# A change to a kernel

A Trainium2 kernel in raw Bass. Each change is traced through the code before it is run; then its result is given, and at the end why.

## The inputs

From the reference program:

~~~python
kernel_name = 'mk_adaln_ffn_d1_seqx_r8_919c57'
~~~

The reference program's inputs, by name, type and shape:

~~~text
x: float32 [16, 128, 128]
fside_Bx1x1024x16_0: float32 [16, 1, 128, 16]
cond_1024: float32 [16, 128]
L0_cond_W: float32 [128, 128]
L0_cond_fc_bias: float32 [128]
L0_ffn_gate_w: float32 [16, 128]
L0_ffn_up_w: float32 [16, 512, 128]
L0_ffn_up_b: float32 [16, 512]
L0_ffn_gw: float32 [16, 512, 128]
L0_ffn_gb: float32 [16, 512]
L0_ffn_down_w: float32 [16, 128, 512]
L0_ffn_down_b: float32 [16, 128]
L0_ffn_sh_gate_w: float32 [256, 128]
L0_ffn_sh_up_w: float32 [256, 128]
L0_ffn_sh_down_w: float32 [128, 256]
~~~

## The kernel

This version passes the check below.

~~~python
from contextlib import ExitStack
import concourse.bass as bass
from concourse import mybir
ALU = mybir.AluOpType
ACT = mybir.ActivationFunctionType
AX_X = mybir.AxisListType.X
F32 = mybir.dt.float32
BF16 = mybir.dt.bfloat16
I32 = mybir.dt.int32
P = 128
B = 16
T = B * P
R = 16
E = 16
CAP = T * 2 // E
CT = CAP // P
F = 512
FC = F // P
SH = 256
SC = SH // P
K = P // E
CH = T // K
HB = CH // P
ROW = P + E
UPPER = [4.0 ** (6 - n) for n in range(7)]
LOWER = [4.0 ** (7 - n) / 65536 for n in range(8)]
STEPS = len(UPPER) + len(LOWER)
C_WT, C_COND, C_FCB = 0, 128, 144
C_FIRST = C_FCB + 1
C_GATE, C_ID, C_J, C_UNIT = C_FIRST, C_FIRST + 240, C_FIRST + 368, C_FIRST + 369
C_NEXT = C_UNIT + 3 * STEPS
C_N = C_NEXT + 3 * STEPS
WARM = 8
IN_STEPS, OUT_STEPS = range(0, 14), range(2, STEPS)
SLOTS = B - len(OUT_STEPS)
GATE_AT = P - E
B_ONES, B_HALF, B_LOW, B_IOTA = 0, P, 2 * P, 3 * P
B_BLK = B_IOTA + P * B
B_N = B_BLK + E * B
S_G, S_U, S_D = 0, SH, 2 * SH
S_N = 3 * SH
G_G, G_U, G_GB, G_UB = 0, F, 2 * F, 2 * F + FC
G_N = 2 * F + 2 * FC
def moe_program(nc, xT, fsT, cf, cb, shw, wgu, wd, down_b, out):
    ctx = ExitStack()
    with ctx:
        def sb(name, shape, dt=F32):
            return ctx.enter_context(nc.sbuf_tensor(name, shape, dt))
        def sem(name):
            return ctx.enter_context(nc.semaphore(name))
        table = nc.dram_tensor("h_and_scores", (T, ROW), F32, kind="Internal").ap()
        xT_sb = sb("xT_sb", [P, B, P])
        fsT_sb = sb("fsT_sb", [R, B, P])
        cf_sb = sb("cf_sb", [P, C_N])
        cb_sb = sb("cb_sb", [P, B_N], BF16)
        sh_sb = sb("sh_sb", [P, S_N])
        db_sb = sb("db_sb", [P, E, P])
        wgu_sb = [sb(f"wgu{i}", [P, G_N]) for i in range(2)]
        wd_sb = [sb(f"wd{i}", [P, FC, P]) for i in range(2)]
        biasT = sb("biasT", [P, B])
        weff = sb("weff", [P, B, P])
        hT = sb("hT", [P, T])
        hrow = sb("hrow", [P, B, ROW])
        score = sb("score", [P, CH])
        cand = sb("cand", [P, 3])
        place = sb("place", [P, 1])
        place4 = sb("place4", [P, 1])
        passed = sb("passed", [P, 3])
        coarse = sb("coarse", [P, CH], mybir.dt.uint16)
        fine = sb("fine", [P, CH])
        signs = sb("signs", [P, CH])
        low_half = sb("low_half", [P, CH])
        hits = sb("hits", [P, 2, CH], BF16)
        cnt = sb("cnt", [P, 3], BF16)
        warm = sb("warm", [P, P], BF16)
        spare = sb("spare", [P, 2])
        rank_cnt = sb("rank_cnt", [P, 3], BF16)
        above = sb("above", [P, CH])
        equal = sb("equal", [P, CH])
        zeros = sb("zeros", [P, CH])
        ranks = sb("ranks", [P, 2, CH])
        slot = sb("slot", [P, CH])
        second = sb("second", [P, E, B])
        row_of = sb("row_of", [P, E, B], BF16)
        parts = sb("parts", [P, 2, E, B], BF16)
        sh_silu = [sb(f"sh_silu{i}", [P, SH]) for i in range(2)]
        sh_up = [sb(f"sh_up{i}", [P, SH]) for i in range(2)]
        sh_act = [sb(f"sh_act{i}", [P, SH]) for i in range(2)]
        first = sb("first", [P, B, P])
        onehot = [sb(f"onehot{i}", [P, P, B], BF16) for i in range(2)]
        parts_of = [sb(f"parts_of{i}", [P, CT, 4, B], BF16) for i in range(2)]
        idx_all = sb("idx_all", [P, E, CT], I32)
        idx_g = [sb(f"idx_g{i}", [P, CT], I32) for i in range(2)]
        idx_s = [sb(f"idx_s{i}", [P, CT], I32) for i in range(2)]
        rows = [sb(f"rows{i}", [P, CT, ROW]) for i in range(2)]
        weight = sb("weight", [P, E, CT])
        xinT = [sb(f"xinT{i}", [P, CAP]) for i in range(2)]
        silu = sb("silu", [P, FC, CAP])
        act_sb = [sb(f"act{i}", [P, FC, CAP]) for i in range(2)]
        y_raw = sb("y_raw", [P, CT, P])
        y_sb = [sb(f"y{i}", [P, CT, P]) for i in range(2)]
        bank = [ctx.enter_context(nc.psum_tensor(f"bank{i}", [P, 512], F32)) for i in range(8)]
        WT = cf_sb[:, C_WT:C_WT + P]
        ident = cf_sb[:, C_ID:C_ID + P]
        token = cf_sb[:, C_J:C_J + 1]
        ones = cb_sb[:, B_ONES:B_ONES + P]
        half = cb_sb[:, B_HALF:B_HALF + P]
        halves = score[:].bitcast(mybir.dt.uint16).rearrange("p (c two) -> p c two", two=2)
        lower = cb_sb[:, B_LOW:B_LOW + P]
        iota = cb_sb[:, B_IOTA:B_IOTA + P * B].rearrange("p (m b) -> p m b", b=B)
        block_at = cb_sb[:, B_BLK:B_BLK + E * B].rearrange("p (e b) -> p e b", b=B)
        ld_fs, ld_wt, ld_cf, ld_cb, warm_ready = (
            sem("ld_fs"), sem("ld_wt"), sem("ld_cf"), sem("ld_cb"), sem("warm_ready"))
        ld_x = [sem(f"ld_x{g}") for g in range(4)]
        ld_sh, ld_db = sem("ld_sh"), sem("ld_db")
        ld_wgu = [sem(f"ld_wgu{i}") for i in range(2)]
        ld_wd = [sem(f"ld_wd{i}") for i in range(2)]
        bias_ready, lowrank_ready, weff_ready = sem("bias_ready"), sem("lowrank_ready"), sem("weff_ready")
        y_ready, h_ready, hrow_T, hrow_ready = sem("y_ready"), sem("h_ready"), sem("hrow_T"), sem("hrow_ready")
        logits_ready, score_ready, scoreT, hscore_ready = (
            sem("logits_ready"), sem("score_ready"), sem("scoreT"), sem("hscore_ready"))
        counted, counted_act, summed, cand_ready, fine_ready, low_ready, coarse_ready = (
            sem("counted"), sem("counted_act"), sem("summed"), sem("cand_ready"), sem("fine_ready"), sem("low_ready"),
            sem("coarse_ready"))
        sh_gu, sh_up_ready, sh_act_ready, sh_down, first_ready = (
            sem("sh_gu"), sem("sh_up_ready"), sem("sh_act_ready"), sem("sh_down"), sem("first_ready"))
        rank_counted, offs_ready, slot_ready, slotT, chain = (
            sem("rank_counted"), sem("offs_ready"), sem("slot_ready"), sem("slotT"), sem("chain"))
        parts_ready, pool_turn, second_ready = sem("parts_ready"), sem("pool_turn"), sem("second_ready")
        table_done = [sem(f"table_done{i}") for i in range(2)]
        first_done = [sem(f"first_done{i}") for i in range(2)]
        onehot_ready, idx_summed, idx_ready = sem("onehot_ready"), sem("idx_summed"), sem("idx_ready")
        gathered = [sem(f"gathered{i}") for i in range(2)]
        scattered = [sem(f"scattered{i}") for i in range(2)]
        xin_T, xin_ready = sem("xin_T"), sem("xin_ready")
        gu_ready, silu_ready, act_ready = sem("gu_ready"), sem("silu_ready"), sem("act_ready")
        down_ready, y_read, y_done = sem("down_ready"), sem("y_read"), sem("y_done")
        def loads(s, e):
            return e // 2 * s + s
        UNROLL = 4
        TURNS = (E - 4) // UNROLL
        sh_bank = [bank[1], bank[7]]
        def shared_behind(n, finish, start):
            if n in OUT_STEPS:
                finish(OUT_STEPS.index(n))
            if n in IN_STEPS:
                start(IN_STEPS.index(n))
        def shared_slot(n, finish, start):
            if len(OUT_STEPS) + n < B:
                finish(len(OUT_STEPS) + n)
            if len(IN_STEPS) + n < B:
                start(len(IN_STEPS) + n)
        block = ctx.enter_context(nc.Block())
        @block.sync
        def _(sp):
            sp.dma_start(fsT_sb[:], fsT).then_inc(ld_fs, 16)
            for g in range(4):
                sp.dma_start(xT_sb[:, 4 * g:4 * g + 4, :], xT[:, 4 * g:4 * g + 4, :]).then_inc(ld_x[g], 16)
            sp.dma_start(cf_sb[:, C_FIRST:], cf[:, C_FIRST:]).then_inc(ld_cf, 16)
            sp.dma_start(cb_sb[:], cb).then_inc(ld_cb, 16)
            sp.dma_start(sh_sb[:], shw).then_inc(ld_sh, 16)
            for e in range(2):
                sp.dma_start(wgu_sb[e][:], wgu[e]).then_inc(ld_wgu[e], 16)
                sp.dma_start(wd_sb[e][:], wd[e]).then_inc(ld_wd[e], 16)
            sp.dma_start(db_sb[:], down_b.partition_broadcast(P)).then_inc(ld_db, 16)
            sp.wait_ge(hrow_ready, 4)
            sp.wait_ge(hscore_ready, 1)
            trows = table.rearrange("(b p) c -> p b c", p=P)
            for n in range(2):
                sp.dma_start(trows[:, 8 * n:8 * n + 8, :], hrow[:, 8 * n:8 * n + 8, :]).then_inc(table_done[n], 16)
            orows = out.rearrange("b p c -> p b c")
            for n in range(2):
                sp.wait_ge(first_ready, 8 * n + 8)
                sp.dma_start(orows[:, 8 * n:8 * n + 8, :], first[:, 8 * n:8 * n + 8, :]).then_inc(first_done[n], 16)
            def load_gu(e, p):
                sp.wait_ge(act_ready, e * FC - FC)
                sp.dma_start(wgu_sb[p][:], wgu[bass.ds(e, 1)].rearrange("o p c -> (o p) c")).then_inc(ld_wgu[p], 16)
            def load_d(e, p):
                sp.wait_ge(down_ready, e - 1)
                sp.dma_start(wd_sb[p][:], wd[bass.ds(e, 1)].rearrange("o p c d -> (o p) c d")).then_inc(ld_wd[p], 16)
            with sp.Fori(0, (E - 2) // 2) as i:
                for u in range(2):
                    load_gu(i * 2 + (2 + u), u)
                    load_d(i * 2 + (2 + u), u)
            for s in scattered:
                sp.wait_ge(s, 16 * CT * E // 2)
        @block.tensor
        def _(pe):
            def keep_warm(n, to=bank[7]):
                for _ in range(n):
                    pe.matmul(to[:, :], nc.const_aps.tensor(1.0, [P, P], BF16),
                              nc.const_aps.tensor(1.0, [P, 512], BF16), start=True, stop=True)
            keep_warm(WARM)
            def low_rank(g):
                for n in range(4):
                    f = fsT_sb[:, 4 * g + n, :]
                    mm = pe.matmul(bank[g][:, n * P:(n + 1) * P], f, f, start=True, stop=True)
                mm.then_inc(lowrank_ready, 1)
                keep_warm(1)
            def project(g):
                pe.wait_ge(weff_ready, g + 1)
                pe.wait_ge(ld_x[g], 16)
                for n in range(4):
                    mm = pe.matmul(bank[4 + g][:, n * P:(n + 1) * P], weff[:, 4 * g + n, :],
                                   xT_sb[:, 4 * g + n, :], start=True, stop=True)
                mm.then_inc(y_ready, 1)
            def logits(g):
                for k in range(g * 4 // HB, (g + 1) * 4 // HB):
                    pe.wait_ge(h_ready, max(HB * (k + 1), 4))
                    at = C_GATE + GATE_AT - E * k
                    mm = pe.matmul(bank[4][:, 0:CH], cf_sb[:, at:at + P], hT[:, k * CH:(k + 1) * CH],
                                   start=(k == 0), stop=(k == K - 1))
                if g == 3:
                    mm.then_inc(logits_ready, 1)
            def h_rows(g):
                for b in range(4 * g, 4 * g + 4):
                    tr = pe.transpose(bank[g][:, b % 4 * P:(b % 4 + 1) * P], hT[:, b * P:(b + 1) * P], ident)
                tr.then_inc(hrow_T, 1)
            pe.wait_ge(ld_fs, 16)
            low_rank(0)
            low_rank(1)
            project(0)
            low_rank(2)
            project(1)
            low_rank(3)
            project(2)
            pe.wait_ge(ld_cf, 16)
            logits(0)
            project(3)
            h_rows(0)
            logits(1)
            h_rows(1)
            logits(2)
            logits(3)
            h_rows(2)
            h_rows(3)
            def shared_in(t):
                if t > 1:
                    pe.wait_ge(sh_up_ready, t - 1)
                for c in range(2 * SC):
                    mm = pe.matmul(sh_bank[t % 2][:, c * P:(c + 1) * P], sh_sb[:, c * P:(c + 1) * P],
                                   hT[:, t * P:(t + 1) * P], start=True, stop=True)
                mm.then_inc(sh_gu, 1)
            def shared_out(t):
                if t:
                    pe.wait_ge(first_ready, t)
                pe.matmul(bank[2][:, 0:P], xT_sb[:, t, :], ident, start=True, stop=False)
                pe.wait_ge(sh_act_ready, t + 1)
                for c in range(SC):
                    mm = pe.matmul(bank[2][:, 0:P], sh_act[t % 2][:, c * P:(c + 1) * P],
                                   sh_sb[:, S_D + c * P:S_D + (c + 1) * P], start=False, stop=(c == SC - 1))
                mm.then_inc(sh_down, 1)
            def sum_counts(n):
                pe.wait_ge(counted, n + 1)
                pe.matmul(bank[0][:, 0:2], ones, cnt[:, 0:2], start=True, stop=True)
                pe.wait_ge(counted_act, n + 1)
                pe.matmul(bank[0][:, 2:3], half, cnt[:, 2:3], start=True, stop=True).then_inc(summed, 1)
            pe.wait_ge(ld_cb, 16)
            pe.wait_ge(ld_sh, 16)
            pe.wait_ge(hrow_ready, 3)
            keep_warm(4)
            pe.wait_ge(score_ready, 1)
            for h in range(HB):
                tr = pe.transpose(bank[5][:, h * P:(h + 1) * P], score[:, h * P:(h + 1) * P], ident)
            tr.then_inc(scoreT, 1)
            keep_warm(5)
            for n in range(STEPS):
                sum_counts(n)
                shared_behind(n, shared_out, shared_in)
            slot_n = iter(range(SLOTS))
            def shared_next():
                shared_slot(next(slot_n), shared_out, shared_in)
            pe.wait_ge(rank_counted, 1)
            pe.matmul(bank[0][:, 8:10], lower, rank_cnt[:, 1:3], start=True, stop=False)
            pe.matmul(bank[0][:, 8:10], ones, rank_cnt[:, 0:2], start=False, stop=True).then_inc(offs_ready, 1)
            shared_next()
            pe.wait_ge(slot_ready, 1)
            for h in range(HB):
                tr = pe.transpose(bank[3][:, h * P:(h + 1) * P], slot[:, h * P:(h + 1) * P], ident)
            tr.then_inc(slotT, 1)
            keep_warm(6, bank[6])
            def sum_indices(e, p, ahead):
                pe.wait_ge(onehot_ready, e + 1)
                if ahead:
                    pe.wait_ge(idx_ready, e)
                for b in range(B):
                    mm = pe.matmul(bank[0][:, 0:4 * CT], onehot[p][:, :, b],
                                   parts_of[p][:, :, :, b].rearrange("p n q -> p (n q)"),
                                   start=(b == 0), stop=(b == B - 1))
                mm.then_inc(idx_summed, 1)
            def transpose_rows(e, p, ahead):
                pe.wait_ge(gathered[p], loads(16 * CT, e))
                if ahead:
                    pe.wait_ge(xin_ready, e)
                for c in range(CT):
                    tr = pe.transpose(bank[3][:, c * P:(c + 1) * P], rows[p][:, c, 0:P], ident)
                tr.then_inc(xin_T, 1)
            def gate_up(e, p, ahead):
                pe.wait_ge(xin_ready, e + 1)
                pe.wait_ge(ld_wgu[p], loads(16, e))
                for f in range(FC):
                    if ahead:
                        pe.wait_ge(act_ready, e * FC + (f + 1 - FC))
                    pe.matmul(bank[4 + f][:, 0:CAP], wgu_sb[p][:, G_G + f * P:G_G + (f + 1) * P], xinT[p][:],
                              start=True, stop=True)
                    pe.matmul(bank[4 + f][:, CAP:2 * CAP], wgu_sb[p][:, G_U + f * P:G_U + (f + 1) * P],
                              xinT[p][:], start=True, stop=True).then_inc(gu_ready, 1)
            def down(e, p, ahead):
                pe.wait_ge(act_ready, e * FC + FC)
                pe.wait_ge(ld_wd[p], loads(16, e))
                if ahead:
                    pe.wait_ge(y_read, e)
                for c in range(CT):
                    for f in range(FC):
                        mm = pe.matmul(bank[2][:, c * P:(c + 1) * P], act_sb[p][:, f, c * P:(c + 1) * P],
                                       wd_sb[p][:, f, :], start=(f == 0), stop=(f == FC - 1))
                mm.then_inc(down_ready, 1)
            def expert(e, p):
                transpose_rows(e + 1, 1 - p, True)
                gate_up(e, p, True)
                sum_indices(e + 3, 1 - p, True)
                down(e - 1, 1 - p, True)
            sum_indices(0, 0, False)
            shared_next()
            keep_warm(2, bank[6])
            sum_indices(1, 1, True)
            shared_next()
            keep_warm(4, bank[6])
            sum_indices(2, 0, True)
            keep_warm(4, bank[6])
            transpose_rows(0, 0, False)
            pe.wait_ge(sh_up_ready, B)
            gate_up(0, 0, False)
            transpose_rows(1, 1, True)
            sum_indices(3, 1, True)
            pe.wait_ge(first_ready, B)
            with pe.Fori(0, TURNS) as i:
                for u in range(UNROLL):
                    expert(i * UNROLL + (1 + u), (1 + u) % 2)
            for e in range(E - 3, E):
                if e + 1 < E:
                    transpose_rows(e + 1, 1 - e % 2, True)
                gate_up(e, e % 2, True)
                down(e - 1, 1 - e % 2, True)
            down(E - 1, 1, True)
        @block.scalar
        def _(act):
            act.dma_start(cf_sb[:, 0:C_FIRST], cf[:, 0:C_FIRST]).then_inc(ld_wt, 16)
            act.wait_ge(warm_ready, 1)
            act.activation(spare[:, 0:1], warm[:, 0:1], ACT.Gelu)
            act.wait_ge(bias_ready, 1)
            for b in range(B):
                if b % 4 == 0:
                    act.wait_ge(y_ready, b // 4 + 1)
                act.activation(hT[:, b * P:(b + 1) * P], bank[4 + b // 4][:, b % 4 * P:(b % 4 + 1) * P],
                               ACT.Gelu, bias=biasT[:, b:b + 1]).then_inc(h_ready, 1)
            act.wait_ge(logits_ready, 1)
            act.activation(score[:], bank[4][:, 0:CH], ACT.Sigmoid).then_inc(score_ready, 1)
            act.wait_ge(score_ready, 1)
            def second_part():
                act.wait_ge(second_ready, 1)
                act.activation(parts[:, 0], second[:], ACT.Copy, scale=token).then_inc(parts_ready, 1)
            def count_third(n):
                act.wait_ge(cand_ready, n + 1)
                if n:
                    act.wait_ge(summed, n)
                if n == 1:
                    act.wait_ge(coarse_ready, 1)
                if n == len(UPPER):
                    act.wait_ge(fine_ready, 1)
                with nc.allow_low_precision(reason="integers up to 256"):
                    data = (coarse[:] if n else halves[:, :, 1]) if n < len(UPPER) else fine[:]
                    act.activation(signs[:], data, ACT.Sign,
                                   bias=cand[:, 2:3], accum_out=cnt[:, 2:3]).then_inc(counted_act, 1)
            def shared_read(t):
                act.wait_ge(sh_gu, t + 1)
                if t > 1:
                    act.wait_ge(sh_act_ready, t - 1)
                act.activation(sh_silu[t % 2][:], sh_bank[t % 2][:, 0:SH], ACT.Silu)
                act.activation(sh_up[t % 2][:], sh_bank[t % 2][:, SH:2 * SH], ACT.Copy).then_inc(sh_up_ready, 1)
            def shared_y(t):
                act.wait_ge(sh_down, t + 1)
                act.activation(first[:, t, :], bank[2][:, 0:P], ACT.Copy).then_inc(first_ready, 1)
            count_third(0)
            act.activation(coarse[:], halves[:, :, 1], ACT.Copy).then_inc(coarse_ready, 1)
            act.activation(spare[:, 1:2], warm[:, 0:1], ACT.Silu)
            act.activation(low_half[:], halves[:, :, 0], ACT.Copy, scale=1.0 / 65536).then_inc(low_ready, 1)
            for n in range(1, STEPS):
                count_third(n)
                shared_behind(n - 1, shared_y, shared_read)
                if n == 1:
                    act.wait_ge(scoreT, 1)
                    act.activation(hrow[:, :, P:ROW].rearrange("p (k h) e -> p h k e", h=HB),
                                   bank[5][:, 0:CH].rearrange("p (h k e) -> p h k e", h=HB, k=K), ACT.Copy
                                   ).then_inc(hscore_ready, 1)
            shared_behind(STEPS - 1, shared_y, shared_read)
            for n in range(SLOTS):
                if n == 1:
                    second_part()
                shared_slot(n, shared_y, shared_read)
            def read_rows(e, p, ahead):
                act.wait_ge(gathered[p], loads(16 * CT, e))
                act.activation(weight[:, bass.ds(e, 1), :].rearrange("p o c -> p (o c)"),
                               rows[p][:, :, bass.ds(P + e, 1)].rearrange("p c o -> p (c o)"), ACT.Copy)
                act.wait_ge(xin_T, e + 1)
                if ahead:
                    act.wait_ge(gu_ready, e * FC - FC)
                act.activation(xinT[p][:], bank[3][:, 0:CAP], ACT.Copy).then_inc(xin_ready, 1)
            def silus(e, p, ahead):
                for f in range(FC):
                    act.wait_ge(gu_ready, e * FC + (f + 1))
                    if ahead:
                        act.wait_ge(act_ready, e * FC + (f + 1 - FC))
                    act.activation(silu[:, f, :], bank[4 + f][:, 0:CAP], ACT.Silu,
                                   bias=wgu_sb[p][:, G_GB + f:G_GB + f + 1]).then_inc(silu_ready, 1)
            act.wait_ge(ld_wgu[0], 16)
            read_rows(0, 0, False)
            silus(0, 0, False)
            read_rows(1, 1, False)
            with act.Fori(0, TURNS) as i:
                for u in range(UNROLL):
                    e = i * UNROLL + (1 + u)
                    read_rows(e + 1, u % 2, True)
                    act.wait_ge(ld_wgu[1 - u % 2], loads(16, e))
                    silus(e, 1 - u % 2, True)
            for e in range(E - 3, E):
                if e + 1 < E:
                    read_rows(e + 1, (e + 1) % 2, True)
                act.wait_ge(ld_wgu[e % 2], loads(16, e))
                silus(e, e % 2, True)
        @block.gpsimd
        def _(pool):
            def shared_mul(t, p, ahead):
                pool.wait_ge(sh_up_ready, t + 1)
                if ahead:
                    pool.wait_ge(sh_down, t - 1)
                pool.tensor_tensor(sh_act[p][:], sh_silu[p][:], sh_up[p][:], ALU.mult).then_inc(sh_act_ready, 1)
            for t in range(2):
                shared_mul(t, t, False)
            with pool.Fori(1, len(IN_STEPS) // 2) as i:
                for u in range(2):
                    shared_mul(i * 2 + u, u, True)
            pool.wait_ge(second_ready, 1)
            pool.wait_ge(ld_cb, 16)
            pool.tensor_tensor(parts[:, 1], second[:], block_at, ALU.mult).then_inc(parts_ready, 1)
            shared_mul(B - 2, 0, True)
            def gather(e, p, ahead):
                pool.wait_ge(idx_ready, e + 1)
                if ahead:
                    pool.wait_ge(xin_ready, e - 1)
                pool.sem_inc(pool_turn, 1)
                for c in range(CT):
                    pool.indirect_dma_start(rows[p][:, c, :], None, table,
                                            bass.IndirectOffsetOnAxis(ap=idx_g[p][:, c:c + 1], axis=0)
                                            ).then_inc(gathered[p], 16)
            def scatter(e, p):
                pool.wait_ge(y_done, e + 1)
                pool.wait_ge(scattered[1 - p], (e + 1) // 2 * (16 * CT))
                pool.sem_inc(pool_turn, 1)
                for c in range(CT):
                    pool.indirect_dma_start(out.rearrange("b p c -> (b p) c"),
                                            bass.IndirectOffsetOnAxis(ap=idx_s[p][:, c:c + 1], axis=0),
                                            y_sb[p][:, c, :], None, compute_op=ALU.add
                                            ).then_inc(scattered[p], 16)
            for n in range(2):
                pool.wait_ge(table_done[n], 16)
            gather(0, 0, False)
            shared_mul(B - 1, 1, True)
            gather(1, 1, False)
            gather(2, 0, True)
            gather(3, 1, True)
            for n in range(2):
                pool.wait_ge(first_done[n], 16)
            with pool.Fori(0, TURNS) as i:
                for u in range(UNROLL):
                    gather(i * UNROLL + (4 + u), u % 2, True)
                    scatter(i * UNROLL + u, u % 2)
            for e in range(E - 4, E):
                scatter(e, e % 2)
        @block.vector
        def _(dve):
            linked = [0]
            def link(ins):
                linked[0] += 1
                ins.then_inc(chain, 1)
                dve.wait_ge(chain, linked[0])
            dve.memset(warm[:], 0.0).then_inc(warm_ready, 1)
            dve.memset(zeros[:], 0.0)
            dve.memset(rank_cnt[:], 0.0)
            dve.wait_ge(ld_wt, 16)
            dve.tensor_scalar(biasT[:], cf_sb[:, C_COND:C_COND + B], cf_sb[:, C_FCB:C_FCB + 1], None, ALU.add
                              ).then_inc(bias_ready, 1)
            for g in range(4):
                dve.wait_ge(lowrank_ready, g + 1)
                dve.scalar_tensor_tensor(weff[:, 4 * g:4 * g + 4, :],
                                         bank[g][:, :].rearrange("p (b o) -> p b o", b=4), 1.0 / (P * R),
                                         WT[:, None, :].broadcast_to([P, 4, P]), ALU.mult, ALU.add
                                         ).then_inc(weff_ready, 1)
            for g in range(4):
                dve.wait_ge(hrow_T, g + 1)
                dve.tensor_copy(hrow[:, 4 * g:4 * g + 4, 0:P], bank[g][:, :].rearrange("p (b o) -> p b o", b=4)
                                ).then_inc(hrow_ready, 1)
            dve.wait_ge(ld_cf, 16)
            link(dve.tensor_copy(cand[:], cf_sb[:, C_NEXT:C_NEXT + 3]))
            dve.engine_nop().then_inc(cand_ready, 1)
            dve.wait_ge(ld_cb, 16)
            for p in range(2):
                dve.tensor_scalar(parts_of[p][:, 0, 0, :], block_at[:, 0, :], 0.0, token, ALU.mult, ALU.add)
                dve.tensor_copy(parts_of[p][:, 0, 1, :], block_at[:, 0, :])
                link(dve.memset(parts_of[p][:, 1, 0:2, :], 0.0))
            dve.wait_ge(score_ready, 1)
            for n in range(STEPS):
                upper = n < len(UPPER)
                data = (coarse[:] if n else halves[:, :, 1]) if upper else fine[:]
                first_step = n in (0, len(UPPER))
                last_step = n in (len(UPPER) - 1, STEPS - 1)
                if n == 1:
                    dve.wait_ge(coarse_ready, 1)
                for j in range(2):
                    c = dve.tensor_scalar(hits[:, j, :], data, cand[:, j:j + 1], -CH / 2, ALU.is_ge, ALU.add,
                                          accum_out=cnt[:, j:j + 1])
                c.then_inc(counted, 1)
                if not first_step:
                    link(dve.tensor_scalar(place4[:], place[:], 4.0, None, ALU.mult))
                dve.wait_ge(summed, n + 1)
                link(dve.tensor_scalar(passed[:], bank[0][:, 0:3], float(CAP - T // 2),
                                       0.0 if first_step else place4[:], ALU.is_ge, ALU.add,
                                       accum_out=place[:]))
                if not last_step:
                    unit = C_UNIT + 3 * n
                    nxt = C_NEXT + 3 * (n + 1)
                    dve.scalar_tensor_tensor(cand[:], cf_sb[:, unit:unit + 3], place[:],
                                             cf_sb[:, nxt:nxt + 3], ALU.mult, ALU.add).then_inc(cand_ready, 1)
                    dve.wait_ge(cand_ready, n + 2)
                elif upper:
                    dve.wait_ge(low_ready, 1)
                    dve.scalar_tensor_tensor(fine[:], coarse[:], place[:], low_half[:], ALU.subtract,
                                             ALU.add).then_inc(fine_ready, 1)
                    nxt = C_NEXT + 3 * (n + 1)
                    dve.tensor_copy(cand[:], cf_sb[:, nxt:nxt + 3]).then_inc(cand_ready, 1)
                    dve.wait_ge(cand_ready, n + 2)
            link(dve.tensor_scalar(place4[:], place[:], LOWER[-1], None, ALU.mult))
            dve.tensor_scalar(above[:], fine[:], place4[:], None, ALU.is_gt)
            link(dve.tensor_scalar(equal[:], fine[:], place4[:], None, ALU.is_equal))
            dve.tensor_tensor_scan(ranks[:, 0, :], above[:], zeros[:], 0.0, ALU.add, ALU.add)
            link(dve.tensor_tensor_scan(ranks[:, 1, :], equal[:], zeros[:], 0.0, ALU.add, ALU.add))
            dve.tensor_copy(rank_cnt[:, 1:3], ranks[:, :, CH - 1]).then_inc(rank_counted, 1)
            dve.wait_ge(offs_ready, 1)
            dve.scalar_tensor_tensor(above[:], ranks[:, 0, :], bank[0][:, 8:9], above[:], ALU.add, ALU.mult)
            link(dve.scalar_tensor_tensor(equal[:], ranks[:, 1, :], bank[0][:, 9:10], equal[:], ALU.add, ALU.mult))
            dve.tensor_tensor(slot[:], above[:], equal[:], ALU.add).then_inc(slot_ready, 1)
            dve.wait_ge(slotT, 1)
            at = bank[3][:, 0:CH].rearrange("p (b e) -> p e b", e=E)
            dve.tensor_scalar(second[:], at, float(P), None, ALU.is_gt).then_inc(second_ready, 1)
            dve.wait_ge(second_ready, 1)
            link(dve.scalar_tensor_tensor(row_of[:], second[:], -float(P), at, ALU.mult, ALU.add))
            def one_hot(e, p, ahead):
                if ahead:
                    dve.wait_ge(idx_summed, e - 1)
                dve.tensor_tensor(onehot[p][:], iota, row_of[:, bass.ds(e, 1), :].broadcast_to([P, P, B]),
                                  ALU.is_equal)
                if not ahead:
                    dve.wait_ge(parts_ready, 2)
                of = parts[:, :, bass.ds(e, 1), :].rearrange("p q o b -> p (q o) b")
                dve.tensor_copy(parts_of[p][:, 1, 2:4, :], of)
                dve.tensor_scalar(parts_of[p][:, 0, 2:4, :], of, -1.0, None, ALU.mult).then_inc(onehot_ready, 1)
            def indices(e, p, ahead):
                dve.wait_ge(idx_summed, e + 1)
                if ahead:
                    dve.wait_ge(gathered[p], loads(16 * CT, e - 2))
                pair = bank[0][:, 0:4 * CT].rearrange("p (n q) -> p n q", q=4)
                with nc.allow_low_precision(reason="token numbers"):
                    dve.tensor_reduce(idx_all[:, bass.ds(e, 1), :].rearrange("p o c -> p (o c)"), pair, AX_X,
                                      ALU.add)
                    dve.tensor_reduce(idx_g[p][:], pair, AX_X, ALU.add).then_inc(idx_ready, 1)
            def gated(e, p, ahead):
                if ahead:
                    dve.wait_ge(down_ready, e - 1)
                for f in range(FC):
                    dve.wait_ge(silu_ready, e * FC + (f + 1))
                    dve.scalar_tensor_tensor(act_sb[p][:, f, :], bank[4 + f][:, CAP:2 * CAP],
                                             wgu_sb[p][:, G_UB + f:G_UB + f + 1], silu[:, f, :],
                                             ALU.add, ALU.mult).then_inc(act_ready, 1)
            def weighted(e, p):
                dve.wait_ge(down_ready, e + 1)
                dve.wait_ge(y_done, e)
                dve.tensor_tensor(y_raw[:], bank[2][:, 0:CT * P].rearrange("p (c d) -> p c d", c=CT),
                                  db_sb[:, bass.ds(e, 1), :].broadcast_to([P, CT, P]), ALU.add
                                  ).then_inc(y_read, 1)
                dve.wait_ge(scattered[p], e // 2 * (16 * CT))
                dve.tensor_copy(idx_s[p][:], idx_all[:, bass.ds(e, 1), :].rearrange("p o c -> p (o c)"))
                dve.wait_ge(y_read, e + 1)
                for c in range(CT):
                    last = dve.tensor_scalar(y_sb[p][:, c, :], y_raw[:, c, :],
                                             weight[:, bass.ds(e, 1), c], None, ALU.mult)
                last.then_inc(y_done, 1)
            one_hot(0, 0, False)
            indices(0, 0, False)
            one_hot(1, 1, False)
            one_hot(2, 0, True)
            indices(1, 1, False)
            dve.wait_ge(ld_db, 16)
            dve.wait_ge(ld_wgu[0], 16)
            one_hot(3, 1, True)
            indices(2, 0, True)
            gated(0, 0, False)
            indices(3, 1, True)
            with dve.Fori(0, TURNS) as i:
                for u in range(UNROLL):
                    e = i * UNROLL + (1 + u)
                    p = (1 + u) % 2
                    one_hot(e + 3, 1 - p, True)
                    dve.wait_ge(ld_wgu[p], loads(16, e))
                    gated(e, p, True)
                    indices(e + 3, 1 - p, True)
                    weighted(e - 1, 1 - p)
            for e in range(E - 3, E):
                dve.wait_ge(ld_wgu[e % 2], loads(16, e))
                gated(e, e % 2, True)
                weighted(e - 1, 1 - e % 2)
            weighted(E - 1, 1)
def kernel(x, fside_Bx1x1024x16_0, cond_1024, L0_cond_W, L0_cond_fc_bias, L0_ffn_gate_w, L0_ffn_up_w, L0_ffn_up_b,
           L0_ffn_gw, L0_ffn_gb, L0_ffn_down_w, L0_ffn_down_b, L0_ffn_sh_gate_w, L0_ffn_sh_up_w, L0_ffn_sh_down_w):
    import ml_dtypes
    import numpy as np
    import concourse.bacc as bacc
    from concourse.bass_utils import run_bass_kernel_spmd
    f32 = np.float32
    p = np.arange(P)
    cf = np.zeros((P, C_N), f32)
    cf[:, C_WT:C_WT + P] = np.transpose(L0_cond_W)
    cf[:, C_COND:C_COND + B] = np.transpose(cond_1024)
    cf[:, C_FCB] = L0_cond_fc_bias
    cf[:, C_GATE + GATE_AT:C_GATE + GATE_AT + E] = np.transpose(L0_ffn_gate_w)
    cf[:, C_ID:C_ID + P] = np.eye(P)
    cf[:, C_J] = p
    for n in range(STEPS):
        unit = (UPPER + LOWER)[n]
        half = 0.5 if n < len(UPPER) else 0.5 / 65536
        cf[:, C_UNIT + 3 * n:C_UNIT + 3 * n + 3] = unit, unit, -unit
        cf[:, C_NEXT + 3 * n:C_NEXT + 3 * n + 3] = unit, 2 * unit, half - 3 * unit
    cb = np.zeros((P, B_N), f32)
    same = p[:, None] % E == p[None, :] % E
    cb[:, B_ONES:B_ONES + P] = same
    cb[:, B_HALF:B_HALF + P] = 0.5 * same
    cb[:, B_LOW:B_LOW + P] = same & (p[:, None] // E < p[None, :] // E)
    cb[:, B_IOTA:B_IOTA + P * B] = np.repeat(p + 1, B)
    cb[:, B_BLK:B_BLK + E * B] = np.tile((P * np.arange(B)).reshape(K, HB).T.ravel(), E)
    cb = cb.astype(ml_dtypes.bfloat16)
    def down_layout(w):
        h = w.shape[-1]
        v = np.swapaxes(np.asarray(w), -1, -2)
        v = v.reshape(v.shape[:-2] + (h // P, P, P))
        return np.ascontiguousarray(np.moveaxis(v, -3, -2))
    def bias_layout(v):
        return np.moveaxis(np.asarray(v).reshape(E, FC, P), 1, 2)
    arrays = {
        "xT": np.ascontiguousarray(np.transpose(x, (2, 0, 1))),
        "fsT": np.ascontiguousarray(np.transpose(np.asarray(fside_Bx1x1024x16_0)[:, 0], (2, 0, 1))),
        "cf": cf,
        "cb": cb,
        "shw": np.concatenate([np.transpose(L0_ffn_sh_gate_w), np.transpose(L0_ffn_sh_up_w),
                               down_layout(L0_ffn_sh_down_w).reshape(P, SH)], axis=1),
        "wgu": np.concatenate([np.swapaxes(np.asarray(L0_ffn_gw), 1, 2), np.swapaxes(np.asarray(L0_ffn_up_w), 1, 2),
                               bias_layout(L0_ffn_gb), bias_layout(L0_ffn_up_b)], axis=2),
        "wd": down_layout(L0_ffn_down_w),
        "down_b": np.ascontiguousarray(L0_ffn_down_b),
    }
    nc = bacc.Bacc("TRN2", target_bir_lowering=False, num_devices=1)
    args = [nc.dram_tensor(f"in_{n}", a.shape, mybir.dt.from_np(a.dtype), kind="ExternalInput").ap()
            for n, a in arrays.items()]
    out = nc.dram_tensor("out_0", (B, P, P), F32, kind="ExternalOutput").ap()
    moe_program(nc, *args, out)
    r = run_bass_kernel_spmd(nc, [{f"in_{n}": a for n, a in arrays.items()}], core_ids=[0])
    return r.results[0]["out_0"]
~~~

## The check

Each version is built for the chip and then run in the instruction-level simulator with its race detector on. The run must end, and the outputs must be finite and agree with the reference within bounds. A version can fail by a data race, a semaphore race, a deadlock, NaN or inf, wrong values, a read of memory that it has not written, or a refusal by the build. The simulator fills memory that was never written with NaN and refuses most reads of bytes that still belong to an earlier tile.

## Change 1, to the kernel above

~~~diff
--- before.py
+++ after.py
@@ -7,6 +7,7 @@
 F32 = mybir.dt.float32
 BF16 = mybir.dt.bfloat16
 I32 = mybir.dt.int32
+F32R = mybir.dt.float32r
 P = 128
 B = 16
 T = B * P
@@ -55,7 +56,7 @@
         cb_sb = sb("cb_sb", [P, B_N], BF16)
         sh_sb = sb("sh_sb", [P, S_N])
         db_sb = sb("db_sb", [P, E, P])
-        wgu_sb = [sb(f"wgu{i}", [P, G_N]) for i in range(2)]
+        wgu_sb = [sb(f"wgu{i}", [P, G_N]) for i in range(4)]
         wd_sb = [sb(f"wd{i}", [P, FC, P]) for i in range(2)]
         biasT = sb("biasT", [P, B])
         weff = sb("weff", [P, B, P])
@@ -93,8 +94,11 @@
         idx_g = [sb(f"idx_g{i}", [P, CT], I32) for i in range(2)]
         idx_s = [sb(f"idx_s{i}", [P, CT], I32) for i in range(2)]
         rows = [sb(f"rows{i}", [P, CT, ROW]) for i in range(2)]
-        weight = sb("weight", [P, E, CT])
-        xinT = [sb(f"xinT{i}", [P, CAP]) for i in range(2)]
+        weight = [sb(f"weight{i}", [P, CT]) for i in range(4)]
+        x_hi = [sb(f"x_hi{i}", [P, CAP], F32R) for i in range(2)]
+        x_lo = [sb(f"x_lo{i}", [P, CAP], F32R) for i in range(2)]
+        w_hi = [sb(f"w_hi{i}", [P, 2 * F], F32R) for i in range(2)]
+        w_lo = [sb(f"w_lo{i}", [P, 2 * F], F32R) for i in range(2)]
         silu = sb("silu", [P, FC, CAP])
         act_sb = [sb(f"act{i}", [P, FC, CAP]) for i in range(2)]
         y_raw = sb("y_raw", [P, CT, P])
@@ -113,7 +117,7 @@
             sem("ld_fs"), sem("ld_wt"), sem("ld_cf"), sem("ld_cb"), sem("warm_ready"))
         ld_x = [sem(f"ld_x{g}") for g in range(4)]
         ld_sh, ld_db = sem("ld_sh"), sem("ld_db")
-        ld_wgu = [sem(f"ld_wgu{i}") for i in range(2)]
+        ld_wgu = [sem(f"ld_wgu{i}") for i in range(4)]
         ld_wd = [sem(f"ld_wd{i}") for i in range(2)]
         bias_ready, lowrank_ready, weff_ready = sem("bias_ready"), sem("lowrank_ready"), sem("weff_ready")
         y_ready, h_ready, hrow_T, hrow_ready = sem("y_ready"), sem("h_ready"), sem("hrow_T"), sem("hrow_ready")
@@ -132,11 +136,12 @@
         onehot_ready, idx_summed, idx_ready = sem("onehot_ready"), sem("idx_summed"), sem("idx_ready")
         gathered = [sem(f"gathered{i}") for i in range(2)]
         scattered = [sem(f"scattered{i}") for i in range(2)]
-        xin_T, xin_ready = sem("xin_T"), sem("xin_ready")
+        xin_T, x_hi_ready, x_lo_ready = sem("xin_T"), sem("x_hi_ready"), sem("x_lo_ready")
+        w_hi_ready, w_lo_ready = sem("w_hi_ready"), sem("w_lo_ready")
         gu_ready, silu_ready, act_ready = sem("gu_ready"), sem("silu_ready"), sem("act_ready")
         down_ready, y_read, y_done = sem("down_ready"), sem("y_read"), sem("y_done")
-        def loads(s, e):
-            return e // 2 * s + s
+        def loads(s, e, slots=2):
+            return e // slots * s + s
         UNROLL = 4
         TURNS = (E - 4) // UNROLL
         sh_bank = [bank[1], bank[7]]
@@ -162,6 +167,8 @@
             for e in range(2):
                 sp.dma_start(wgu_sb[e][:], wgu[e]).then_inc(ld_wgu[e], 16)
                 sp.dma_start(wd_sb[e][:], wd[e]).then_inc(ld_wd[e], 16)
+            for e in range(2, 4):
+                sp.dma_start(wgu_sb[e][:], wgu[e]).then_inc(ld_wgu[e], 16)
             sp.dma_start(db_sb[:], down_b.partition_broadcast(P)).then_inc(ld_db, 16)
             sp.wait_ge(hrow_ready, 4)
             sp.wait_ge(hscore_ready, 1)
@@ -173,15 +180,17 @@
                 sp.wait_ge(first_ready, 8 * n + 8)
                 sp.dma_start(orows[:, 8 * n:8 * n + 8, :], first[:, 8 * n:8 * n + 8, :]).then_inc(first_done[n], 16)
             def load_gu(e, p):
-                sp.wait_ge(act_ready, e * FC - FC)
+                sp.wait_ge(act_ready, e * FC - 3 * FC)
                 sp.dma_start(wgu_sb[p][:], wgu[bass.ds(e, 1)].rearrange("o p c -> (o p) c")).then_inc(ld_wgu[p], 16)
             def load_d(e, p):
                 sp.wait_ge(down_ready, e - 1)
                 sp.dma_start(wd_sb[p][:], wd[bass.ds(e, 1)].rearrange("o p c d -> (o p) c d")).then_inc(ld_wd[p], 16)
-            with sp.Fori(0, (E - 2) // 2) as i:
-                for u in range(2):
-                    load_gu(i * 2 + (2 + u), u)
-                    load_d(i * 2 + (2 + u), u)
+            with sp.Fori(0, TURNS) as i:
+                for u in range(UNROLL):
+                    load_gu(i * UNROLL + (4 + u), u)
+                    load_d(i * UNROLL + (2 + u), u % 2)
+            for e in range(E - 2, E):
+                load_d(e, e % 2)
             for s in scattered:
                 sp.wait_ge(s, 16 * CT * E // 2)
         @block.tensor
@@ -291,20 +300,23 @@
             def transpose_rows(e, p, ahead):
                 pe.wait_ge(gathered[p], loads(16 * CT, e))
                 if ahead:
-                    pe.wait_ge(xin_ready, e)
+                    pe.wait_ge(x_lo_ready, e)
                 for c in range(CT):
                     tr = pe.transpose(bank[3][:, c * P:(c + 1) * P], rows[p][:, c, 0:P], ident)
                 tr.then_inc(xin_T, 1)
             def gate_up(e, p, ahead):
-                pe.wait_ge(xin_ready, e + 1)
-                pe.wait_ge(ld_wgu[p], loads(16, e))
+                pe.wait_ge(x_lo_ready, e + 1)
+                pe.wait_ge(w_lo_ready, e * 2 + 2)
                 for f in range(FC):
                     if ahead:
                         pe.wait_ge(act_ready, e * FC + (f + 1 - FC))
-                    pe.matmul(bank[4 + f][:, 0:CAP], wgu_sb[p][:, G_G + f * P:G_G + (f + 1) * P], xinT[p][:],
-                              start=True, stop=True)
-                    pe.matmul(bank[4 + f][:, CAP:2 * CAP], wgu_sb[p][:, G_U + f * P:G_U + (f + 1) * P],
-                              xinT[p][:], start=True, stop=True).then_inc(gu_ready, 1)
+                    for n in range(2):
+                        w = slice(n * F + f * P, n * F + (f + 1) * P)
+                        to = bank[4 + f][:, n * CAP:(n + 1) * CAP]
+                        pe.matmul(to, w_hi[p][:, w], x_hi[p][:], start=True, stop=False)
+                        pe.matmul(to, w_hi[p][:, w], x_lo[p][:], start=False, stop=False)
+                        mm = pe.matmul(to, w_lo[p][:, w], x_hi[p][:], start=False, stop=True)
+                    mm.then_inc(gu_ready, 1)
             def down(e, p, ahead):
                 pe.wait_ge(act_ready, e * FC + FC)
                 pe.wait_ge(ld_wd[p], loads(16, e))
@@ -398,36 +410,54 @@
                 if n == 1:
                     second_part()
                 shared_slot(n, shared_y, shared_read)
-            def read_rows(e, p, ahead):
+            def read_rows(e, p, slot, ahead):
                 act.wait_ge(gathered[p], loads(16 * CT, e))
-                act.activation(weight[:, bass.ds(e, 1), :].rearrange("p o c -> p (o c)"),
+                act.activation(weight[slot][:],
                                rows[p][:, :, bass.ds(P + e, 1)].rearrange("p c o -> p (c o)"), ACT.Copy)
                 act.wait_ge(xin_T, e + 1)
                 if ahead:
                     act.wait_ge(gu_ready, e * FC - FC)
-                act.activation(xinT[p][:], bank[3][:, 0:CAP], ACT.Copy).then_inc(xin_ready, 1)
-            def silus(e, p, ahead):
+                act.activation(x_hi[p][:], bank[3][:, 0:CAP], ACT.Copy).then_inc(x_hi_ready, 1)
+            def upper_weights(e, n, p, slot, ahead):
+                if n == 0:
+                    act.wait_ge(ld_wgu[slot], loads(16, e, 4))
+                    if ahead:
+                        act.wait_ge(gu_ready, e * FC - FC)
+                act.activation(w_hi[p][:, n * F:(n + 1) * F], wgu_sb[slot][:, n * F:(n + 1) * F], ACT.Copy
+                               ).then_inc(w_hi_ready, 1)
+            def silus(e, p, slot, ahead, next_slot, then=True):
                 for f in range(FC):
                     act.wait_ge(gu_ready, e * FC + (f + 1))
                     if ahead:
                         act.wait_ge(act_ready, e * FC + (f + 1 - FC))
                     act.activation(silu[:, f, :], bank[4 + f][:, 0:CAP], ACT.Silu,
-                                   bias=wgu_sb[p][:, G_GB + f:G_GB + f + 1]).then_inc(silu_ready, 1)
-            act.wait_ge(ld_wgu[0], 16)
-            read_rows(0, 0, False)
-            silus(0, 0, False)
-            read_rows(1, 1, False)
+                                   bias=wgu_sb[slot][:, G_GB + f:G_GB + f + 1]).then_inc(silu_ready, 1)
+                    if then and f in (0, 2):
+                        upper_weights(e + 1, f // 2, 1 - p, next_slot, ahead)
+            def scaled(e, p, slot):
+                act.wait_ge(y_read, e + 1)
+                act.wait_ge(scattered[p], e // 2 * (16 * CT))
+                for c in range(CT):
+                    y = act.activation(y_sb[p][:, c, :], y_raw[:, c, :], ACT.Copy,
+                                       scale=weight[slot][:, c:c + 1])
+                y.then_inc(y_done, 1)
+            for n in range(2):
+                upper_weights(0, n, 0, 0, False)
+            read_rows(0, 0, 0, False)
+            silus(0, 0, 0, False, 1)
+            read_rows(1, 1, 1, False)
             with act.Fori(0, TURNS) as i:
                 for u in range(UNROLL):
                     e = i * UNROLL + (1 + u)
-                    read_rows(e + 1, u % 2, True)
-                    act.wait_ge(ld_wgu[1 - u % 2], loads(16, e))
-                    silus(e, 1 - u % 2, True)
+                    read_rows(e + 1, u % 2, (2 + u) % 4, True)
+                    silus(e, 1 - u % 2, (1 + u) % 4, True, (2 + u) % 4)
+                    scaled(e - 1, u % 2, u)
             for e in range(E - 3, E):
                 if e + 1 < E:
-                    read_rows(e + 1, (e + 1) % 2, True)
-                act.wait_ge(ld_wgu[e % 2], loads(16, e))
-                silus(e, e % 2, True)
+                    read_rows(e + 1, (e + 1) % 2, (e + 1) % 4, True)
+                silus(e, e % 2, e % 4, True, (e + 1) % 4, e + 1 < E)
+                scaled(e - 1, (e - 1) % 2, (e - 1) % 4)
+            scaled(E - 1, 1, 3)
         @block.gpsimd
         def _(pool):
             def shared_mul(t, p, ahead):
@@ -447,7 +477,7 @@
             def gather(e, p, ahead):
                 pool.wait_ge(idx_ready, e + 1)
                 if ahead:
-                    pool.wait_ge(xin_ready, e - 1)
+                    pool.wait_ge(x_hi_ready, e - 1)
                 pool.sem_inc(pool_turn, 1)
                 for c in range(CT):
                     pool.indirect_dma_start(rows[p][:, c, :], None, table,
@@ -573,52 +603,61 @@
                     dve.tensor_reduce(idx_all[:, bass.ds(e, 1), :].rearrange("p o c -> p (o c)"), pair, AX_X,
                                       ALU.add)
                     dve.tensor_reduce(idx_g[p][:], pair, AX_X, ALU.add).then_inc(idx_ready, 1)
-            def gated(e, p, ahead):
+            def gated(e, p, slot, ahead):
                 if ahead:
                     dve.wait_ge(down_ready, e - 1)
                 for f in range(FC):
                     dve.wait_ge(silu_ready, e * FC + (f + 1))
                     dve.scalar_tensor_tensor(act_sb[p][:, f, :], bank[4 + f][:, CAP:2 * CAP],
-                                             wgu_sb[p][:, G_UB + f:G_UB + f + 1], silu[:, f, :],
+                                             wgu_sb[slot][:, G_UB + f:G_UB + f + 1], silu[:, f, :],
                                              ALU.add, ALU.mult).then_inc(act_ready, 1)
-            def weighted(e, p):
+            def lower_rows(e, p):
+                dve.wait_ge(x_hi_ready, e + 1)
+                dve.tensor_tensor(x_lo[p][:], bank[3][:, 0:CAP], x_hi[p][:], ALU.subtract).then_inc(x_lo_ready, 1)
+            def lower_weights(e, p, slot):
+                for n in range(2):
+                    dve.wait_ge(w_hi_ready, e * 2 + (n + 1))
+                    dve.tensor_tensor(w_lo[p][:, n * F:(n + 1) * F], wgu_sb[slot][:, n * F:(n + 1) * F],
+                                      w_hi[p][:, n * F:(n + 1) * F], ALU.subtract).then_inc(w_lo_ready, 1)
+            def biased(e, p):
                 dve.wait_ge(down_ready, e + 1)
                 dve.wait_ge(y_done, e)
+                dve.tensor_copy(idx_s[p][:], idx_all[:, bass.ds(e, 1), :].rearrange("p o c -> p (o c)"))
                 dve.tensor_tensor(y_raw[:], bank[2][:, 0:CT * P].rearrange("p (c d) -> p c d", c=CT),
                                   db_sb[:, bass.ds(e, 1), :].broadcast_to([P, CT, P]), ALU.add
                                   ).then_inc(y_read, 1)
-                dve.wait_ge(scattered[p], e // 2 * (16 * CT))
-                dve.tensor_copy(idx_s[p][:], idx_all[:, bass.ds(e, 1), :].rearrange("p o c -> p (o c)"))
-                dve.wait_ge(y_read, e + 1)
-                for c in range(CT):
-                    last = dve.tensor_scalar(y_sb[p][:, c, :], y_raw[:, c, :],
-                                             weight[:, bass.ds(e, 1), c], None, ALU.mult)
-                last.then_inc(y_done, 1)
             one_hot(0, 0, False)
             indices(0, 0, False)
             one_hot(1, 1, False)
             one_hot(2, 0, True)
             indices(1, 1, False)
+            lower_weights(0, 0, 0)
             dve.wait_ge(ld_db, 16)
-            dve.wait_ge(ld_wgu[0], 16)
             one_hot(3, 1, True)
             indices(2, 0, True)
-            gated(0, 0, False)
+            lower_rows(0, 0)
+            gated(0, 0, 0, False)
+            lower_weights(1, 1, 1)
             indices(3, 1, True)
+            lower_rows(1, 1)
             with dve.Fori(0, TURNS) as i:
                 for u in range(UNROLL):
                     e = i * UNROLL + (1 + u)
                     p = (1 + u) % 2
+                    lower_rows(e + 1, 1 - p)
                     one_hot(e + 3, 1 - p, True)
-                    dve.wait_ge(ld_wgu[p], loads(16, e))
-                    gated(e, p, True)
+                    gated(e, p, (1 + u) % 4, True)
+                    lower_weights(e + 1, 1 - p, (2 + u) % 4)
                     indices(e + 3, 1 - p, True)
-                    weighted(e - 1, 1 - p)
+                    biased(e - 1, 1 - p)
             for e in range(E - 3, E):
-                dve.wait_ge(ld_wgu[e % 2], loads(16, e))
-                gated(e, e % 2, True)
-                weighted(e - 1, 1 - e % 2)
-            weighted(E - 1, 1)
+                if e + 1 < E:
+                    lower_rows(e + 1, 1 - e % 2)
+                gated(e, e % 2, e % 4, True)
+                if e + 1 < E:
+                    lower_weights(e + 1, 1 - e % 2, (e + 1) % 4)
+                biased(e - 1, 1 - e % 2)
+            biased(E - 1, 1)
 def kernel(x, fside_Bx1x1024x16_0, cond_1024, L0_cond_W, L0_cond_fc_bias, L0_ffn_gate_w, L0_ffn_up_w, L0_ffn_up_b,
            L0_ffn_gw, L0_ffn_gb, L0_ffn_down_w, L0_ffn_down_b, L0_ffn_sh_gate_w, L0_ffn_sh_up_w, L0_ffn_sh_down_w):
     import ml_dtypes
~~~

### Trace

**Step 1. The hunks in order.**
- `F32R` is added as a dtype.
- `wgu_sb` goes from 2 to 4 slots.
- `weight` becomes four [P, 2] tiles. `xinT` gives way to `x_hi`/`x_lo`, and `w_hi`/`w_lo` are new.
- `ld_wgu` gets four semaphores. `xin_ready` splits into `x_hi_ready`/`x_lo_ready`, `w_hi_ready`/`w_lo_ready` are new, and `loads` takes a slot count.
- SP preloads experts 2 and 3, and the load loop is unrolled by 4.
- PE: `transpose_rows` waits on `x_lo_ready`; `gate_up` runs three F32R matmuls per half of `bank[4 + f]`.
- ACT: `read_rows` writes `x_hi`; `upper_weights` and `scaled` are new, and `scaled` takes the `scattered[p]` wait.
- Pool: `gather` waits on `x_hi_ready`.
- DVE: `lower_rows` and `lower_weights` are new. `weighted` becomes `biased`, which writes `idx_s[p]` and `y_raw`.

**Step 2. Space.** G_N = 1032, so each `wgu` slot is 4128 bytes and two more cost 8256. The w tiles cost 4 × 4096 = 16384, and the x tiles net 2048. The whole SBUF total comes to about 158 KB per partition, well below the roughly 208 KiB usable. The six or so new semaphores are also few.

**Step 3. Are the F32R products right?** `w_hi` is an ACT copy into F32R and `w_lo` is `wgu - w_hi`; the x tiles follow the same scheme. If the copy rounds, hi·hi + hi·lo + lo·hi drops only lo·lo. If it does not round, lo is zero. Both operands of every matmul are F32R, written in that dtype by ACT or DVE. The gate group closes with `stop=True` before the up group's `start=True` clears the bank's bits, so no group is open across the clear. The values hold.

**Step 4. Reuse of x and bank 3.** `read_rows(e)` waits for `gu_ready >= (e-1)*4`, so `gate_up(e-2)`, the last reader of `x_hi[p]` and `x_lo[p]`, is done. `gate_up(e-2)` itself waited for `x_lo_ready >= e-1`, which covers DVE's read of `x_hi`. On bank 3, ACT reads, then `x_hi_ready`, then DVE reads, then `x_lo_ready >= e` admits the next transpose. For e=2: `x_lo_ready >= 2` comes from `lower_rows(1)` in the prologue. The three engines are ordered here.

**Step 5. Weight slots.** `load_gu(e)` waits for `act_ready >= (e-3)*4`, meaning `gated(e-4)` finished. That follows `silus(e-4)` and `gate_up(e-4)`, hence `lower_weights(e-4)`. First trip: e=4 waits for 4. Last: e=15 waits for 48, which is expert 11. `upper_weights(e)` waits `loads(16, e, 4)`: e=4 gives 32 on slot 0, the second load. Its `gu_ready >= (e-1)*4` frees `w_hi[p]` from `gate_up(e-2)`. `lower_weights` waits `w_hi_ready >= 2e+1, 2e+2`, and `gate_up` waits `w_lo_ready >= 2e+2`. These counts match.

**Step 6. Can the prologue or loop hang?** DVE blocks in `lower_weights(0)` after `indices(1)`. ACT reaches `upper_weights(0)` after its last shared slot, which needs PE past `sum_indices(1)`; that needs `onehot_ready` 2 and `idx_ready` 1, both already given. Then `indices(2)`, `lower_rows(0)` and `gate_up(0)` follow one another. In trip e=1, `scaled(0)` needs `y_read` 1, from `biased(0)`, from `down(0)`, which PE reaches after `sum_indices(4)`; DVE issued `one_hot(4)` before that. On SP, `load_gu(e+2)` before `load_d(e)` needs only expert e-2's activations. No cycle appears; the tail (`scaled(15)` after `biased(15)`) also runs out.

**Step 7. `weight` and `y`.** `weight[slot]` is rewritten by `read_rows(e)`. Its previous reader is `scaled(e-4)`; `scaled(e-3)` was ordered behind `biased(e-3)`, which waited `y_done >= e-3`. Within one expert, the write precedes the `x_hi_ready` increment, and the chain through `gate_up`, `down` and `y_read` reaches `scaled`. `y_sb[p]` is guarded by `act.wait_ge(scattered[p], e // 2 * (16 * CT))`. `y_raw` is guarded by `dve.wait_ge(y_done, e)`.

**Step 8. Who guards `idx_s[p]` now?** The removed block had `dve.wait_ge(scattered[p], e // 2 * (16 * CT))` directly before the copy into `idx_s[p]`. In `biased` the copy follows only `dve.wait_ge(down_ready, e + 1)` and `dve.wait_ge(y_done, e)`. The earlier reader of those bytes is `scatter(e-2)`, through `IndirectOffsetOnAxis(ap=idx_s[p][:, c:c + 1], axis=0)`.

Take e=2, p=0. `biased(2)` needs `y_done >= 2`, from `scaled(1)`, which waited `scattered[1] >= 0`: nothing. `scatter(0)` needs `y_done >= 1` to begin, so its completion is not implied.

Does another chain supply it? DVE reaches `biased(2)` in trip 3, after `lower_rows(4)` and `indices(6)`, whose waits reach gather(4). Pool runs gather(4), scatter(0), gather(5), scatter(1), so gather(4) lies before `scatter(0)`. `down_ready >= 3` goes back to `gate_up(3)` and gather(3) or earlier, with PE's own transposes reaching row set 4. None follows `scatter(0)`.

A middle trip, e=4: `y_done >= 4` comes from `scaled(3)`, which waited `scattered[1] >= 32`, meaning `scatter(1)`, hence `scatter(0)`. The reader is `scatter(2)`, issued after gather(6). Trip 5 waits for gather(6) at most. The last, e=15: `scaled(14)` gives `scattered[0] >= 224`, through `scatter(12)`, while the reader is `scatter(13)`. The gap is the same.

The ACT wait in `scaled(e)` does name the right count, but `scaled(e)` begins after `y_read >= e+1`, which is raised after the copy. It comes too late for `idx_s`.

**Step 9. Remaining places.** `gather` waiting `x_hi_ready >= e-1` still covers the `weight` copy and the transpose of rows e-2, because ACT waited `xin_T` first. New `idx_s` contents reach `scatter(e)` through `y_read`, `scaled`, `y_done`; that direction is sound. The `scattered` waits cannot be met early, since `scatter(e)` needs `y_done >= e+1`.

**Step 10. Weighing.** The build, the counts and the arithmetic close. The DVE write of `idx_s[p]` for expert e is unordered against Pool's indirect scatter of expert e-2 from the first reuse on, at e=2. A late scatter would use the wrong rows, but the missing order itself should be met first, as a data race. A pass would need the detector to accept it because the scatter happens to be finished by then.

Verdict before the run: it fails with a data race (chance of passing: 9 in 100).

### Result

The version failed with a data race.

~~~text
RaceCondition: Single-core race (core 0)
WRITE(idx_s0) without proper synchronization with prior op READ(idx_s0) that updates scattered0 to 16, but this WRITE only waited on scattered0 >= 0.
Prior Instruction I-1785 :  PL DMACopy out=[dt.float32@out_0_set:[[128, 2048], [1, 128]]] in=[dt.float32@y0_set:[[256, 128], [1, 128]], dt.int32@idx_s0_set:[[2, 128], [1, 1]], R[Pool_last_index_1783]] queue=qPoolDynamic mode=Copy oob_is_err=True cce_op=AluOpType.add single_packet=False ant_dge_precooked=False  update:S[scattered0]+=16
Current Instruction I-2372 : DVE TensorCopy out=[dt.int32@idx_s0_set:[[2, 128], [1, 2]]] in=[dt.int32@idx_all_set:R[DVE_tmp_2375][[32, 128], [1, 2]]] 
~~~

## Trying a fix

Step 8 found it: `biased(2)` is the current `DVE TensorCopy` writing `idx_s0`; the prior Pool `DMACopy` is a `scatter(0)` part raising `scattered0` to 16. Both parts need 32; the write had waited only for 0. The copy needs its wait back, and `biased` alone writes `idx_s`.

~~~diff
--- before.py
+++ after.py
@@ -623,4 +623,5 @@
                 dve.wait_ge(down_ready, e + 1)
                 dve.wait_ge(y_done, e)
+                dve.wait_ge(scattered[p], e // 2 * (16 * CT))
                 dve.tensor_copy(idx_s[p][:], idx_all[:, bass.ds(e, 1), :].rearrange("p o c -> p (o c)"))
                 dve.tensor_tensor(y_raw[:], bank[2][:, 0:CT * P].rearrange("p (c d) -> p c d", c=CT),
~~~

The count `e // 2 * (16 * CT)` is 32 at e=2 and 224 at e=15, so `scatter(e-2)` has finished before the write. Pool needs `idx_ready >= e + 3` for `gather(e+2)` and `y_done >= e - 1` for `scatter(e-2)`; both precede `biased(e)`, so no cycle appears. The wait in `scaled` still guards `y_sb`. The remaining risk is a hidden race or the F32R values, neither of which this run reached fully. Chance of passing: 88 in 100.

The patched version passed the check.

The run confirms that the restored wait closes the `idx_s` race and that the version ends with accepted values; it was not run on a chip. It cures the fault. Given up: the add into `y_raw`, and with it the `y_read` that frees `bank[2]`, now stands behind `scatter(e-2)`. The wait and copy could follow the add if the copy raised `y_read`; the add would then not stand behind `scatter(e-2)`, but the freeing of `bank[2]` still would. No run tested that.

## Why change 1 failed

The deciding rule is that an engine may overwrite what a DMA reads only when the write is ordered after those reads, here by the full count of the DMA's completion semaphore; it agrees with the Trainium skill's DMA page. Before the change `weighted` kept `dve.wait_ge(scattered[p], e // 2 * (16 * CT))` directly before the copy. By the code nothing orders even the start of `scatter(0)` before the overwrite, so on a chip expert 0's rows could be added at expert 2's tokens (not run).

The trace in hindsight. Step 8 decided it. Its counts recompute: `indices(6)` needs gather(4), e=4 reaches `scatter(1)` and gather(6), and e=15 has `scattered[0] >= 224`, that is `scatter(12)`.

Step 2's "six or so new semaphores" holds: six are declared (`ld_wgu` two, the x pair two, the w pair two), a net gain of five since `xin_ready` goes.

The patched version, which adds one wait, supports the closings of steps 3 to 7 and 9 for this check. Step 10's wrong rows are not run; the message shows only the missing order.

To carry over. When a change moves part of a block to another engine, list every tile that the block's wait guarded and check that each write left behind, here to the index tile of a scatter still in flight, is still ordered after the earlier reads, by its own wait or by another chain.
